# A change to a kernel

A Trainium2 kernel in raw Bass. Each change is traced through the code before it is run; then its result is given, and at the end why.

## The inputs

From the reference program:

~~~python
kernel_name = 'mk_adaln_d1_jaxref_r8_32c2e7'
~~~

The reference program's inputs, by name, type and shape:

~~~text
L0_attn_hidden_states: float32 [2, 1024, 256]
L0_attn_c_attn_w: float32 [256, 768]
L0_attn_c_attn_b: float32 [768]
L0_attn_c_proj_w: float32 [256, 256]
L0_attn_c_proj_b: float32 [256]
L0_attn_cam_gate: float32 [128]
L0_attn_cam_w0: float32 [1]
L0_attn_cam_w1: float32 [1]
L0_ffn_proj1: float32 [1024, 256]
L0_ffn_proj1_bias: float32 [1024]
L0_ffn_proj2: float32 [256, 1024]
L0_ffn_proj2_bias: float32 [256]
L0_ffn_gate_w: float32 [256, 8]
L0_c: float32 [2, 256]
L0_wmod: float32 [256, 1536]
~~~

## The kernel

This version passes the check below. Parts that the changes do not touch are left out, as marked.

~~~python
import concourse.bass as bass
from concourse import mybir
from contextlib import ExitStack
F32 = mybir.dt.float32
F32R = mybir.dt.float32r
ACT = mybir.ActivationFunctionType
ALU = mybir.AluOpType
AX = mybir.AxisListType
P = 128
B, S, E, H = 2, 1024, 256, 1024
DK = 128
EC, HC = E // P, H // P
T = S // P
HALF = 512
TH = HALF // P
QSCALE = 0.25
EPS = 1e-5
DEPTH = 0.5
NV = DK + E
UNITS = 2 * T
C_CT, C_BQ, C_BK, C_BVC, C_BV, C_GATE, C_B1, C_W0, C_W1 = 0, 4, 6, 8, 9, 11, 12, 20, 21
NCOLS = 22
def adaln_block_kernel(nc, x, cols, wmod, w_attn, wv_t, wp, rows, w1_t, w2_t, out):
    x_v = x.rearrange("b (t p) e -> p (b t) e", p=P)
# ... lines 25 to 27 left out
    with ctx:
        def sb(name, shape, dt=F32, scope=ctx):
            return scope.enter_context(nc.sbuf_tensor(name, shape, dt))
        def sem(name):
            return ctx.enter_context(nc.semaphore(name))
        x_all = sb("x_all", [P, B * T, E])
        ident = sb("ident", [P, P])
        cols_sb = sb("cols_sb", [P, NCOLS])
        exps = sb("exps", [P, EC * B + 1])
        sct = sb("sct", [P, EC, B])
        lw_arg = sb("lw_arg", [P, 1])
        lw_scaled = sb("lw_scaled", [P, 1])
        lw_scr = sb("lw_scr", [P, 1])
        bq_scaled = sb("bq_scaled", [P, EC])
        gate_bias = sb("gate_bias", [P, 1])
        minus_half = sb("minus_half", [P, TH])
        modc = sb("modc", [P, B, 8])
        gates = sb("gates", [P, B, 2, E])
        consts = sb("consts", [P, B, 2, E])
        wqk_hi, wqk_lo = (sb(f"wqk_{n}", [P, EC, 2 * E], F32R) for n in ("hi", "lo"))
        wv_hi, wv_lo = (sb(f"wv_{n}", [P, EC, NV], F32R) for n in ("hi", "lo"))
        w1_hi, w1_lo = (sb(f"w1_{n}", [P, EC, H], F32R) for n in ("hi", "lo"))
        w2_hi, w2_lo = (sb(f"w2_{n}", [P, HC, E], F32R) for n in ("hi", "lo"))
        bst = sb("bst", [P, T, 6])
        mv = sb("mv", [P, T, 2])
        ve = sb("ve", [P, T])
        rstd = sb("rstd", [P, T])
        xn = sb("xn", [P, TH, E])
        h32 = sb("h32", [P, 2, HALF])
        f32s = sb("f32s", [P, 3, HALF])
        q_hi, q_lo = (sb(f"q_{n}", [P, EC, S], F32R) for n in ("hi", "lo"))
        k_hi, k_lo = (sb(f"k_{n}", [P, EC, S], F32R) for n in ("hi", "lo"))
        v_hi, v_lo = (sb(f"v_{n}", [P, T, NV], F32R) for n in ("hi", "lo"))
# ... lines 61 to 70 left out
        ht_hi, ht_lo = (sb(f"ht_{n}", [P, EC, S], F32R) for n in ("hi", "lo"))
        with raw:
            wattn_raw = sb("wattn_raw", [P, EC, 3 * E], scope=raw)
            wvt_raw = sb("wvt_raw", [P, EC, E], scope=raw)
            wp_raw = sb("wp_raw", [P, EC, E], scope=raw)
            scb = sb("scb", [P, EC, B, P // B], scope=raw)
            bvb = sb("bvb", [P, EC, P], scope=raw)
# ... lines 78 to 81 left out
        pt_hi, pt_lo = (sb(f"pt_{n}", [P, 2, T, 2 * P], F32R) for n in ("hi", "lo"))
        gt_hi, gt_lo = (a[:, :, :, :].rearrange("p a t n -> p (a t n)")
                        .rearrange("p (h n) -> p h n", n=HALF) for a in (pt_hi, pt_lo))
        s_ps = [ctx.enter_context(nc.psum_tensor(f"s_ps{i}", [P, 2 * HALF], F32)) for i in range(2)]
        t_ps = [ctx.enter_context(nc.psum_tensor(f"t_ps{i}", [P, HALF], F32)) for i in range(2)]
        a_ps = [ctx.enter_context(nc.psum_tensor(f"a_ps{i}", [P, HALF], F32)) for i in range(2)]
        def s_bank(k):
            return s_ps[k // 2][:, (k % 2) * HALF:(k % 2 + 1) * HALF]
        def f(ap):
            return ap.bitcast(F32)
        cols_in, wmod1_in, wmod2_in, wqk_in, wv_in, wvt_in, wp_in, rows_in, w1_in, w2_in = (
            sem(n) for n in ("cols_in", "wmod1_in", "wmod2_in", "wqk_in", "wv_in", "wvt_in", "wp_in", "rows_in",
                             "w1_in", "w2_in"))
        x_in = [sem(f"x_in{i}") for i in range(2 * B)]
        const_ready, ident_ready, bias_ready, lw_ready, exps_ready, plus1_ready, recip_ready, sct_ready, silu_ready, \
            mod1_psum, mod2_psum, mod_copied, mod_ready, gate_psum, gate_copied, gates_spread, gate_abs, gate_sign, gate_floor, \
            wvp_psum, row_psum, row_added, const_other, consts_ready, wqk_hi_ready, wqk_lo_ready, \
# ... lines 99 to 109 left out
        bst_ready, mv_ready, ve_ready, rstd_ready = (
            [lsem(f"{name}{norm}_ready", 2) for norm in (1, 2)] for name in ("bst", "mv", "ve", "rstd"))
        xn_ready = lsem("xn_ready", 4)
        ht_psum = lsem("ht_psum", 8)
        h32_ready = lsem("h32_ready", 8)
        hhi_ready = lsem("hhi_ready", 8)
        hlo_ready = lsem("hlo_ready", 8)
        qk_psum = lsem("qk_psum", 8)
        qk32_ready = lsem("qk32_ready", 8)
        qkhi_ready = lsem("qkhi_ready", 8)
        qklo_ready = lsem("qklo_ready", 8)
        v_psum = lsem("v_psum", T)
# ... lines 122 to 149 left out
        def wait(eng, s, it, k):
            assert 1 <= k <= per[s]
            eng.wait_ge(s, it * per[s] + k)
        def mm3(o, st_hi, st_lo, mv_hi, mv_lo, first=True, last=True):
            nc.tensor.matmul(o, st_hi, mv_hi, start=first, stop=False)
            nc.tensor.matmul(o, st_hi, mv_lo, start=False, stop=False)
            return nc.tensor.matmul(o, st_lo, mv_hi, start=False, stop=last)
# ... lines 157 to 162 left out
        A_JOBS = [(0, "wvp", 0)]
# ... lines 164 to 168 left out
        A_READ_OUT = {"v": vlo_ready, "qk": qk32_ready, "ctx": tanh_ready, "pv": o1_ready, "f2": t2_ready,
                      "wvp": wv_lo_ready, "gate": gate_copied, "row": row_added}
        T_JOBS = []
        for b in range(B):
            if b == 0:
                T_JOBS += [(0, "mod", 0)]
            T_JOBS += [(b, "h", r) for r in range(4)]
            if b == 0:
                T_JOBS += [(0, "mod", 1)]
            T_JOBS += [(b, "p", n) for n in range(2 * UNITS)] + [(b, "h", r) for r in range(4, 8)]
        T_READ_OUT = {"h": h32_ready, "p": ptlo_ready, "mod": mod_copied}
        def a_bank(b, kind, k):
            return a_ps[A_JOBS.index((b, kind, k)) % 2]
        def t_bank(b, kind, k):
            return t_ps[T_JOBS.index((b, kind, k)) % 2]
        def read_out(jobs, signals, job):
            n = jobs.index(job)
            if n < 2:
                return None
            b, kind, k = jobs[n - 2]
            s = signals[kind]
            return s, b * per.get(s, 0) + k + 1
        def gelu_of(n):
            return prob[:, (n % 6) // 2, (n % 2) * HALF:(n % 2 + 1) * HALF]
        def own_half(b):
            return slice(b * P // B, (b + 1) * P // B)
        def other_half(b):
            return own_half(B - 1 - b)
        def add_result(eng, e, b, t):
            wait(eng, t2_ready, b, t + 1)
            wait(eng, x2c_ready, b, t + 1)
            xt = x_all[:, b * T + t, :]
            e.tensor_tensor(xt, xt, o1[:, t % 2, :], ALU.add).then_inc(y_ready, 1)
        QK_JOBS = [(0, 0), (2, 0), (2, 1), (0, 1), (1, 0), (3, 0), (1, 1), (3, 1)]
        block = ctx.enter_context(nc.Block())
        @block.sync
        def _(sp):
            def load_x(h):
                sp.dma_start(x_all[:, h * TH:(h + 1) * TH, :], x_v[:, h * TH:(h + 1) * TH, :]).then_inc(x_in[h], 16)
            wa = w_attn.rearrange("(c p) n -> p c n", p=P)
            wm = wmod.rearrange("(c p) n -> p c n", p=P)
            sp.dma_start(cols_sb[:, :], cols).then_inc(cols_in, 16)
            load_x(0)
            sp.dma_start(wmod1_raw[:, :, :], wm[:, :, 0:2 * E]).then_inc(wmod1_in, 16)
            sp.dma_start(wattn_raw[:, :, 0:2 * E], wa[:, :, 0:2 * E]).then_inc(wqk_in, 16)
            load_x(1)
            sp.dma_start(wvt_raw[:, :, :], wv_t.rearrange("(c p) n -> p c n", p=P)).then_inc(wvt_in, 16)
            sp.dma_start(wp_raw[:, :, :], wp.rearrange("(c p) n -> p c n", p=P)).then_inc(wp_in, 16)
            sp.dma_start(wattn_raw[:, :, 2 * E:3 * E], wa[:, :, 2 * E:3 * E]).then_inc(wv_in, 16)
            sp.dma_start(wmod2_raw[:, :, :], wm[:, :, 2 * E:6 * E]).then_inc(wmod2_in, 16)
            sp.dma_start(consts[:, 0, :, :].rearrange("p v n -> p (v n)"), rows.partition_broadcast(P))\
                .then_inc(rows_in, 16)
            load_x(2)
            load_x(3)
            sp.wait_ge(gate_floor, 2)
            for b in range(B):
                src = gate_own[own_half(b), :].rearrange("p (v n) -> p v n", v=2)
                for half in (own_half(b), other_half(b)):
                    sp.dma_start(gates[half, b, :, :], src).then_inc(gates_spread, 16)
            wait(sp, v_psum, 0, T)
            wait(sp, qk_psum, 0, 8)
            sp.dma_start(w1_raw[:, :, :], w1_t.rearrange("(c p) n -> p c n", p=P)).then_inc(w1_in, 16)
            sp.dma_start(w2_raw[:, :, :], w2_t.rearrange("(c p) n -> p c n", p=P)).then_inc(w2_in, 16)
            for b in range(B):
                for t in range(T):
                    wait(sp, y_ready, b, t + 1)
                    sp.dma_start(out_v[:, b * T + t, :], x_all[:, b * T + t, :]).then_inc(y_out, 16)
            sp.wait_ge(y_out, 16 * B * T)
        @block.gpsimd
        def _(pool):
            G = nc.gpsimd
            G.memset(ident[:, :], 0.0).then_inc(const_ready, 1)
            G.memset(minus_half[:, :], -0.5).then_inc(const_ready, 1)
            pool.wait_ge(const_ready, 2)
            G.affine_select(out=ident[:, :], in_=ident[:, :], compare_op=ALU.not_equal, fill=1.0,
                            base=0, pattern=[[-1, P]], channel_multiplier=1).then_inc(ident_ready, 1)
            def inv_std(b, n):
                h = slice((n % 2) * TH, (n % 2 + 1) * TH)
                wait(pool, ve_ready[n // 2], b, n % 2 + 1)
                G.tensor_tensor(rstd[:, h], ve[:, h], minus_half[:, :], ALU.pow).then_inc(rstd_ready[n // 2], 1)
            def divide_by_sum(b, u):
                wait(pool, rinv_ready, b, u + 1)
                G.tensor_scalar(prob[:, u % 3, :], prob[:, u % 3, :], rinv[:, u:u + 1], 1.0,
                                ALU.mult, ALU.mult).then_inc(pnorm_ready, 1)
            def split_ffn(n):
                src, hi, lo, arrived = (w1_raw, w1_hi, w1_lo, w1_in) if n < 4 else (w2_raw, w2_hi, w2_lo, w2_in)
# ... lines 255 to 274 left out
            def floor_gates():
# ... lines 276 to 280 left out
                G.tensor_scalar(gate_own, gate_own, 4.0, 0.5, ALU.mult, ALU.max).then_inc(gate_floor, 1)
                pool.wait_ge(gate_floor, 1)
                G.tensor_tensor(gate_own, gate_own, gate_sgn, ALU.mult).then_inc(gate_floor, 1)
            def finish_consts():
                pool.wait_ge(row_added, 1)
                pool.wait_ge(gates_spread, 16 * 2 * B)
                G.tensor_tensor(consts[:, 1, :, :], consts[:, 0, :, :], gates[:, 1, :, :], ALU.mult).then_inc(const_other, 1)
                pool.wait_ge(const_other, 1)
                G.tensor_tensor(consts[:, 0, :, :], consts[:, 0, :, :], gates[:, 0, :, :], ALU.mult).then_inc(consts_ready, 1)
            inv_std(0, 0)
            pool.wait_ge(wqk_hi_ready, 1)
            G.tensor_tensor(wqk_lo[:, :, :], wattn_raw[:, :, 0:2 * E], f(wqk_hi[:, :, :]), ALU.subtract)\
                .then_inc(wqk_lo_ready, 1)
            inv_std(0, 1)
            for b in range(B):
                for s in range(UNITS):
                    if s < T:
# ... lines 298 to 330 left out
        def _(act):
            A = nc.scalar.activation
            act.wait_ge(cols_in, 16)
            A(exps[:, 0:EC * B], cols_sb[:, C_CT:C_CT + EC * B], ACT.Exp, scale=-1.0).then_inc(exps_ready, 1)
            act.wait_ge(lw_ready, 1)
            A(exps[:, EC * B:EC * B + 1], lw_arg[:, :], ACT.Exp, scale=-1.0).then_inc(exps_ready, 1)
            act.wait_ge(wqk_in, 16)
            A(wqk_hi[:, :, :], wattn_raw[:, :, 0:2 * E], ACT.Copy).then_inc(wqk_hi_ready, 1)
            def affine(b, r):
                wait(act, ht_psum, b, r + 1)
                if r >= 2 or b:
                    act.wait_ge(hlo_ready, b * 8 + r - 1)
                act.wait_ge(mod_ready, 1 + r // 4)
                v = 4 * (r // 4) + r % 2
                A(h32[:, r % 2, :], t_bank(b, "h", r)[:, :], ACT.Identity,
                  scale=modc[:, b, v + 2:v + 3], bias=modc[:, b, v:v + 1]).then_inc(h32_ready, 1)
            def qk_bias(b, j):
                m, h = QK_JOBS[j]
                wait(act, qk_psum, b, j + 1)
                if j >= 3:
                    wait(act, qklo_ready, b, j - 2)
                src = s_bank(j) if j < 4 else a_bank(b, "qk", j)[:, :]
                if m < 2:
                    a = A(f32s[:, j % 3, :], src, ACT.Identity, scale=QSCALE, bias=bq_scaled[:, m:m + 1])
                else:
                    a = A(f32s[:, j % 3, :], src, ACT.Identity, bias=cols_sb[:, C_BK + m - 2:C_BK + m - 1])
                a.then_inc(qk32_ready, 1)
            def v_high(b, t):
                wait(act, v_psum, b, t + 1)
                A(v_hi[:, t, :], a_bank(b, "v", t)[:, 0:NV], ACT.Copy).then_inc(vhi_ready, 1)
            def prob_high(b, u):
                for g in range(2):
                    wait(act, t_psum, b, 2 * u + g + 1)
                    if b == 0 and u == 0:
                        act.wait_ge(wv_lo_ready, 1)
                    A(pt_hi[:, (u // 2) % 2, 4 * g:4 * g + 4, (u % 2) * P:(u % 2 + 1) * P],
                      t_bank(b, "p", 2 * u + g)[:, :].rearrange("p (t n) -> p t n", n=P),
                      ACT.Copy).then_inc(pthi_ready, 1)
            def softmax_exp(b, u):
                wait(act, nmax_ready, b, u + 1)
                if b and u < 3:
                    wait(act, glo_ready, b - 1, 2 * HC)
                if u >= 3:
                    wait(act, t_psum, b, 2 * (u - 2))
                A(prob[:, u % 3, :], s_ps[u % 2][:, :], ACT.Exp, bias=nmax[:, u:u + 1],
                  accum_out=rsum[:, u:u + 1]).then_inc(exp_ready, 1)
# ... lines 377 to 385 left out
            def gelu(b, n):
                wait(act, f1_psum, b, n + 1)
                if n >= 6:
                    wait(act, glo_ready, b, n - 5)
                A(gelu_of(n), s_bank(n % 4), ACT.Gelu,
                  bias=cols_sb[:, C_B1 + n % HC:C_B1 + n % HC + 1]).then_inc(gelu_ready, 1)
                wait(act, gelu_ready, b, n + 1)
                A(gt_hi[:, n % HC, :], gelu_of(n), ACT.Copy).then_inc(ghi_ready, 1)
            affine(0, 0)
            affine(0, 1)
            for b in range(B):
                if b == 0:
                    act.wait_ge(wv_in, 16)
                    A(wv_hi[:, :, 0:DK], wattn_raw[:, :, 2 * E:2 * E + DK], ACT.Copy)
                    act.wait_ge(wvp_psum, 1)
                    A(wv_hi[:, :, DK:NV], a_bank(0, "wvp", 0)[:, :].rearrange("p (c n) -> p c n", c=EC), ACT.Copy)\
                        .then_inc(wv_hi_ready, 1)
                    affine(0, 2)
                    affine(0, 3)
                for j in range(0 if b == 0 else 1, 4):
                    qk_bias(b, j)
                    if j >= 1:
                        v_high(b, j - 1)
                for s in range(UNITS + 2):
                    if s >= 2:
# ... lines 411 to 440 left out
        @block.vector
        def _(dve):
            V = nc.vector
            dve.wait_ge(cols_in, 16)
            V.tensor_scalar(lw_arg[:, :], cols_sb[:, C_W1:C_W1 + 1], DEPTH, cols_sb[:, C_W0:C_W0 + 1],
                            ALU.mult, ALU.add).then_inc(lw_ready, 1)
            V.tensor_scalar(bq_scaled[:, :], cols_sb[:, C_BQ:C_BQ + 2], QSCALE, None, ALU.mult)
            V.tensor_tensor(gate_bias[:, :], cols_sb[:, C_BVC:C_BVC + 1], cols_sb[:, C_GATE:C_GATE + 1], ALU.mult)
            V.tensor_copy(bvb[:, :, :], cols_sb[:, C_BV:C_BV + 2].rearrange("p (c a) -> p c a", a=1)
                          .to_broadcast([P, EC, P])).then_inc(bias_ready, 1)
            dve.wait_ge(exps_ready, 2)
            V.tensor_scalar(exps[:, :], exps[:, :], 1.0, None, ALU.add).then_inc(plus1_ready, 1)
            dve.wait_ge(plus1_ready, 1)
            V.reciprocal(exps[:, :], exps[:, :]).then_inc(recip_ready, 1)
            dve.wait_ge(recip_ready, 1)
            V.tensor_tensor(sct[:, :, :], cols_sb[:, C_CT:C_CT + EC * B].rearrange("p (c b) -> p c b", b=B),
                            exps[:, 0:EC * B].rearrange("p (c b) -> p c b", b=B), ALU.mult).then_inc(sct_ready, 1)
            V.tensor_scalar(lw_scaled[:, :], exps[:, EC * B:EC * B + 1], QSCALE, None, ALU.mult)
            dve.wait_ge(sct_ready, 1)
            V.tensor_copy(scb[:, :, :, :].rearrange("p c b n -> p (c b) n"),
                          sct[:, :, :].rearrange("p c b -> p (c b)").rearrange("p (m a) -> p m a", a=1)
                          .to_broadcast([P, EC * B, P // B])).then_inc(silu_ready, 1)
            def norm_stats(b, n):
                h = n % 2
                if n < 2:
                    dve.wait_ge(x_in[2 * b + h], 16)
                for t in range(h * TH, (h + 1) * TH):
                    if n >= 2:
                        wait(dve, x2_ready, b, t + 1)
                    last = V.bn_stats(bst[:, t, :], x_all[:, b * T + t, :])
                last.then_inc(bst_ready[n // 2], 1)
                wait(dve, bst_ready[n // 2], b, n % 2 + 1)
                for t in range(h * TH, (h + 1) * TH):
                    last = V.bn_aggr(mv[:, t, :], bst[:, t, :])
                last.then_inc(mv_ready[n // 2], 1)
                wait(dve, mv_ready[n // 2], b, n % 2 + 1)
                V.tensor_scalar(ve[:, h * TH:(h + 1) * TH], mv[:, h * TH:(h + 1) * TH, 1], EPS, None, ALU.add)\
                    .then_inc(ve_ready[n // 2], 1)
            def norm_apply(b, n):
                h = n % 2
                wait(dve, rstd_ready[n // 2], b, n % 2 + 1)
                if n or b:
                    dve.wait_ge(ht_psum, b * 8 + 2 * n)
                for t in range(TH):
                    j = h * TH + t
                    last = V.tensor_scalar(xn[:, t, :], x_all[:, b * T + j, :], mv[:, j, 0:1], rstd[:, j:j + 1],
                                           ALU.subtract, ALU.mult)
                last.then_inc(xn_ready, 1)
            def h_split(b, r):
                h, c = (r // 2) % 2, r % 2
                wait(dve, h32_ready, b, r + 1)
                if b == 0 and r == 4:
                    dve.wait_ge(wffn_lo, 8)
                dst = (slice(None), c, slice(h * HALF, (h + 1) * HALF))
                V.tensor_copy(ht_hi[dst], h32[:, r % 2, :]).then_inc(hhi_ready, 1)
                wait(dve, hhi_ready, b, r + 1)
                V.tensor_tensor(ht_lo[dst], h32[:, r % 2, :], f(ht_hi[dst]), ALU.subtract).then_inc(hlo_ready, 1)
            def qk_split(b, j):
                m, h = QK_JOBS[j]
                hi, lo = (q_hi, q_lo) if m < 2 else (k_hi, k_lo)
                dst = (slice(None), m % 2, slice(h * HALF, (h + 1) * HALF))
                wait(dve, qk32_ready, b, j + 1)
                V.tensor_copy(hi[dst], f32s[:, j % 3, :]).then_inc(qkhi_ready, 1)
                wait(dve, qkhi_ready, b, j + 1)
                V.tensor_tensor(lo[dst], f32s[:, j % 3, :], f(hi[dst]), ALU.subtract).then_inc(qklo_ready, 1)
            def v_low(b, t):
                wait(dve, vhi_ready, b, t + 1)
                V.tensor_tensor(v_lo[:, t, :], a_bank(b, "v", t)[:, 0:NV], f(v_hi[:, t, :]), ALU.subtract)\
                    .then_inc(vlo_ready, 1)
# ... lines 510 to 554 left out
            def mod_columns(n):
                dve.wait_ge((mod1_psum, mod2_psum)[n], 1)
                V.tensor_copy(modc[:, :, 4 * n:4 * n + 4],
                              t_bank(0, "mod", n)[:, 0:8].rearrange("p (b v) -> p b v", b=B)).then_inc(mod_copied, 1)
                dve.wait_ge(mod_copied, n + 1)
                c = modc[:, :, 4 * n + 2:4 * n + 4]
                V.tensor_scalar(c, c, 1.0, None, ALU.add).then_inc(mod_ready, 1)
            norm_stats(0, 0)
            norm_apply(0, 0)
            mod_columns(0)
            norm_stats(0, 1)
            h_split(0, 0)
            h_split(0, 1)
            norm_apply(0, 1)
            for b in range(B):
                if b == 0:
                    dve.wait_ge(wv_hi_ready, 1)
                    V.tensor_tensor(wv_lo[:, :, 0:DK], wattn_raw[:, :, 2 * E:2 * E + DK], f(wv_hi[:, :, 0:DK]), ALU.subtract)
                    V.tensor_tensor(wv_lo[:, :, DK:NV], a_bank(0, "wvp", 0)[:, :].rearrange("p (c n) -> p c n", c=EC),
                                    f(wv_hi[:, :, DK:NV]), ALU.subtract).then_inc(wv_lo_ready, 1)
                    h_split(0, 2)
                    h_split(0, 3)
                for j in range(0 if b == 0 else 1, 4):
                    qk_split(b, j)
                    if j >= 1:
                        v_low(b, j - 1)
                for s in range(UNITS + 2):
                    if s < UNITS:
# ... lines 583 to 647 left out
        def _(pe):
            M = nc.tensor.matmul
            def a_free(b, kind, k):
                if (w := read_out(A_JOBS, A_READ_OUT, (b, kind, k))) is not None:
                    pe.wait_ge(*w)
            def t_free(b, kind, k):
                if (w := read_out(T_JOBS, T_READ_OUT, (b, kind, k))) is not None:
                    pe.wait_ge(*w)
            def modulation(n):
                pe.wait_ge((wmod1_in, wmod2_in)[n], 16)
                pe.wait_ge(sct_ready, 1)
                t_free(0, "mod", n)
                o = t_bank(0, "mod", n)[:, 0:8].rearrange("p (b v) -> p b v", b=B)
                for v in range(4):
                    w, col = (wmod1_raw, v * P) if n == 0 else (wmod2_raw, E + v * P)
                    for k in range(EC):
                        last = M(o[:, :, v], w[:, k, col:col + P], sct[:, k, :], start=k == 0, stop=k == EC - 1)
                last.then_inc((mod1_psum, mod2_psum)[n], 1)
            def gate_rows():
                pe.wait_ge(wmod2_in, 16)
                pe.wait_ge(silu_ready, 1)
                a_free(0, "gate", 0)
                for v, col in enumerate((0, 3 * E)):
                    for k in range(EC):
                        last = M(a_bank(0, "gate", 0)[:, v * E:(v + 1) * E],
                                 scb[:, k, :, :].rearrange("p b n -> p (b n)"), wmod2_raw[:, k, col:col + E],
                                 start=k == 0, stop=k == EC - 1)
                last.then_inc(gate_psum, 1)
            def fold_projection():
                pe.wait_ge(wvt_in, 16)
                pe.wait_ge(wp_in, 16)
                o = a_bank(0, "wvp", 0)
                for m in range(EC):
                    for k in range(EC):
                        last = M(o[:, m * E:(m + 1) * E], wvt_raw[:, k, m * P:(m + 1) * P], wp_raw[:, k, :],
                                 start=k == 0, stop=k == EC - 1)
                last.then_inc(wvp_psum, 1)
            def bias_row():
                pe.wait_ge(bias_ready, 1)
# ... lines 687 to 690 left out
            def h_transpose(b, r):
                wait(pe, xn_ready, b, r // 2 + 1)
                t_free(b, "h", r)
                c = r % 2
                for t in range(TH):
                    last = nc.tensor.transpose(t_bank(b, "h", r)[:, t * P:(t + 1) * P], xn[:, t, c * P:(c + 1) * P],
                                               ident[:, :])
                last.then_inc(ht_psum, 1)
            def qk_project(b, j):
                m, h = QK_JOBS[j]
                if j < 4:
                    wait(pe, hlo_ready, b, 2 * h + 2)
                    if b:
                        wait(pe, gelu_ready, b - 1, 2 * HC - 3 + j)
                    o = s_bank(j)
                else:
                    a_free(b, "qk", j)
                    o = a_bank(b, "qk", j)[:, :]
                n = slice(h * HALF, (h + 1) * HALF)
                for k in range(EC):
                    last = mm3(o, wqk_hi[:, k, m * P:(m + 1) * P], wqk_lo[:, k, m * P:(m + 1) * P],
                               ht_hi[:, k, n], ht_lo[:, k, n], k == 0, k == EC - 1)
                last.then_inc(qk_psum, 1)
            def v_project(b, t):
                wait(pe, hlo_ready, b, 2 * (t // TH) + 2)
                a_free(b, "v", t)
                n = slice(t * P, (t + 1) * P)
                for k in range(EC):
                    last = mm3(a_bank(b, "v", t)[:, 0:NV], ht_hi[:, k, n], ht_lo[:, k, n], wv_hi[:, k, :],
                               wv_lo[:, k, :], k == 0, k == EC - 1)
                last.then_inc(v_psum, 1)
            def scores(b, u):
                n = slice((u % T) * P, (u % T + 1) * P)
                if u == 0:
                    wait(pe, qklo_ready, b, 3)
                if u == 2:
                    wait(pe, qklo_ready, b, 4)
                if u == 1:
                    wait(pe, qk32_ready, b, 4)
                if u >= 2:
                    wait(pe, exp_ready, b, u - 1)
                if u == T:
                    wait(pe, qklo_ready, b, 8)
                if u >= T and u % 2 == 0:
                    wait(pe, qplo_ready, b, (u - T) // 2 + 1)
# ... lines 736 to 782 left out
            def ffn_down(b, i, c0, c1):
# ... lines 784 to 786 left out
                for c in range(c0, c1):
                    if i % TH == 0:
                        wait(pe, glo_ready, b, (i // TH) * HC + c + 1)
                    last = mm3(a_bank(b, "f2", i)[:, 0:E], gt_hi[:, c, n], gt_lo[:, c, n], w2_hi[:, c, :],
                               w2_lo[:, c, :], c == 0, c == HC - 1)
                if c1 == HC:
                    last.then_inc(f2_psum, 1)
            modulation(0)
            pe.wait_ge(ident_ready, 1)
            h_transpose(0, 0)
            h_transpose(0, 1)
            fold_projection()
            pe.wait_ge(wqk_lo_ready, 1)
            qk_project(0, 0)
            h_transpose(0, 2)
            h_transpose(0, 3)
            for b in range(B):
                for j in range(1, 4):
                    qk_project(b, j)
                    if b == 0 and j == 1:
                        pe.wait_ge(wv_lo_ready, 1)
                    if j >= 1:
                        v_project(b, j - 1)
                for s in range(UNITS + 2):
                    if s < UNITS:
# ... lines 812 to 860 left out
def kernel(L0_attn_hidden_states, L0_attn_c_attn_w, L0_attn_c_attn_b, L0_attn_c_proj_w, L0_attn_c_proj_b,
# ... lines 862 to 873 left out
        np.broadcast_to(np.asarray(L0_attn_cam_w0), (P, 1)), np.broadcast_to(np.asarray(L0_attn_cam_w1), (P, 1))], axis=1)
# ... lines 875 to 888 left out
    args = [nc.dram_tensor(n, a.shape, mybir.dt.from_np(a.dtype), kind="ExternalInput").ap() for n, a in arrays.items()]
    out = nc.dram_tensor("out", (B, S, E), F32, kind="ExternalOutput").ap()
# ... lines 891 to 894 left out
~~~

## The check

Each version is built for the chip and then run in the instruction-level simulator with its race detector on. The run must end, and the outputs must be finite and agree with the reference within bounds. A version can fail by a data race, a semaphore race, a deadlock, NaN or inf, wrong values, a read of memory that it has not written, or a refusal by the build. The simulator fills memory that was never written with NaN and refuses most reads of bytes that still belong to an earlier tile.

## Change 1, to the kernel above

~~~diff
--- before.py
+++ after.py
@@ -92,7 +92,10 @@
         cols_in, wmod1_in, wmod2_in, wqk_in, wv_in, wvt_in, wp_in, rows_in, w1_in, w2_in = (
             sem(n) for n in ("cols_in", "wmod1_in", "wmod2_in", "wqk_in", "wv_in", "wvt_in", "wp_in", "rows_in",
                              "w1_in", "w2_in"))
-        x_in = [sem(f"x_in{i}") for i in range(2 * B)]
+        x_in = [sem(f"x_in{i}") for i in range(TH + 2)]
+        warm_ready, wv_raw_hi, wv_raw_lo = (sem(n) for n in ("warm_ready", "wv_raw_hi", "wv_raw_lo"))
+        bst_first, mv_first, ve_first, rstd_first, xn_first = (
+            sem(n) for n in ("bst_first", "mv_first", "ve_first", "rstd_first", "xn_first"))
         const_ready, ident_ready, bias_ready, lw_ready, exps_ready, plus1_ready, recip_ready, sct_ready, silu_ready, \
             mod1_psum, mod2_psum, mod_copied, mod_ready, gate_psum, gate_copied, gates_spread, gate_abs, gate_sign, gate_floor, \
             wvp_psum, row_psum, row_added, const_other, consts_ready, wqk_hi_ready, wqk_lo_ready, \
@@ -170,8 +173,6 @@
                       "wvp": wv_lo_ready, "gate": gate_copied, "row": row_added}
         T_JOBS = []
         for b in range(B):
-            if b == 0:
-                T_JOBS += [(0, "mod", 0)]
             T_JOBS += [(b, "h", r) for r in range(4)]
             if b == 0:
                 T_JOBS += [(0, "mod", 1)]
@@ -186,6 +187,8 @@
             if n < 2:
                 return None
             b, kind, k = jobs[n - 2]
+            if (b, kind) == (0, "h") and k < 4:
+                return hlo_ready, max(k + 1, 2)
             s = signals[kind]
             return s, b * per.get(s, 0) + k + 1
         def gelu_of(n):
@@ -203,23 +206,25 @@
         block = ctx.enter_context(nc.Block())
         @block.sync
         def _(sp):
-            def load_x(h):
-                sp.dma_start(x_all[:, h * TH:(h + 1) * TH, :], x_v[:, h * TH:(h + 1) * TH, :]).then_inc(x_in[h], 16)
+            def load_x(i, t, n):
+                sp.dma_start(x_all[:, t:t + n, :], x_v[:, t:t + n, :]).then_inc(x_in[i], 16)
             wa = w_attn.rearrange("(c p) n -> p c n", p=P)
             wm = wmod.rearrange("(c p) n -> p c n", p=P)
+            load_x(0, 0, 2)
             sp.dma_start(cols_sb[:, :], cols).then_inc(cols_in, 16)
-            load_x(0)
+            load_x(1, 2, 2)
             sp.dma_start(wmod1_raw[:, :, :], wm[:, :, 0:2 * E]).then_inc(wmod1_in, 16)
             sp.dma_start(wattn_raw[:, :, 0:2 * E], wa[:, :, 0:2 * E]).then_inc(wqk_in, 16)
-            load_x(1)
             sp.dma_start(wvt_raw[:, :, :], wv_t.rearrange("(c p) n -> p c n", p=P)).then_inc(wvt_in, 16)
             sp.dma_start(wp_raw[:, :, :], wp.rearrange("(c p) n -> p c n", p=P)).then_inc(wp_in, 16)
+            load_x(2, 4, 2)
+            load_x(3, 6, 2)
             sp.dma_start(wattn_raw[:, :, 2 * E:3 * E], wa[:, :, 2 * E:3 * E]).then_inc(wv_in, 16)
             sp.dma_start(wmod2_raw[:, :, :], wm[:, :, 2 * E:6 * E]).then_inc(wmod2_in, 16)
             sp.dma_start(consts[:, 0, :, :].rearrange("p v n -> p (v n)"), rows.partition_broadcast(P))\
                 .then_inc(rows_in, 16)
-            load_x(2)
-            load_x(3)
+            load_x(4, T, TH)
+            load_x(5, T + TH, TH)
             sp.wait_ge(gate_floor, 2)
             for b in range(B):
                 src = gate_own[own_half(b), :].rearrange("p (v n) -> p v n", v=2)
@@ -242,6 +247,29 @@
             pool.wait_ge(const_ready, 2)
             G.affine_select(out=ident[:, :], in_=ident[:, :], compare_op=ALU.not_equal, fill=1.0,
                             base=0, pattern=[[-1, P]], channel_multiplier=1).then_inc(ident_ready, 1)
+            pool.wait_ge(cols_in, 16)
+            G.tensor_scalar(lw_arg[:, :], cols_sb[:, C_W1:C_W1 + 1], DEPTH, cols_sb[:, C_W0:C_W0 + 1],
+                            ALU.mult, ALU.add).then_inc(lw_ready, 1)
+            G.tensor_scalar(bq_scaled[:, :], cols_sb[:, C_BQ:C_BQ + 2], QSCALE, 1.0, ALU.mult, ALU.mult)
+            G.tensor_tensor(gate_bias[:, :], cols_sb[:, C_BVC:C_BVC + 1], cols_sb[:, C_GATE:C_GATE + 1], ALU.mult)
+            pool.wait_ge(exps_ready, 2)
+            G.tensor_scalar(exps[:, :], exps[:, :], 1.0, 1.0, ALU.add, ALU.mult).then_inc(plus1_ready, 1)
+            pool.wait_ge(recip_ready, 1)
+            G.tensor_tensor(sct[:, :, :], cols_sb[:, C_CT:C_CT + EC * B].rearrange("p (c b) -> p c b", b=B),
+                            exps[:, 0:EC * B].rearrange("p (c b) -> p c b", b=B), ALU.mult).then_inc(sct_ready, 1)
+            G.tensor_scalar(lw_scaled[:, :], exps[:, EC * B:EC * B + 1], QSCALE, 1.0, ALU.mult, ALU.mult)
+            def inv_std_pair(h, g):
+                n = slice(h * TH + 2 * g, h * TH + 2 * g + 2)
+                pool.wait_ge(ve_ready[0] if g else ve_first, h + 1)
+                G.tensor_tensor(rstd[:, n], ve[:, n], minus_half[:, 0:2], ALU.pow)\
+                    .then_inc(rstd_ready[0] if g else rstd_first, 1)
+            def wqk_low(i):
+                pool.wait_ge(wqk_hi_ready, i + 1)
+                for k in range(EC):
+                    src, hi, lo = (a[:, k, :].rearrange("p (v m n) -> p v m n", m=EC, n=P)[:, :, i, :]
+                                   for a in (wattn_raw[:, :, 0:2 * E], wqk_hi, wqk_lo))
+                    last = G.tensor_tensor(lo, src, f(hi), ALU.subtract)
+                last.then_inc(wqk_lo_ready, 1)
             def inv_std(b, n):
                 h = slice((n % 2) * TH, (n % 2 + 1) * TH)
                 wait(pool, ve_ready[n // 2], b, n % 2 + 1)
@@ -287,11 +315,22 @@
                 G.tensor_tensor(consts[:, 1, :, :], consts[:, 0, :, :], gates[:, 1, :, :], ALU.mult).then_inc(const_other, 1)
                 pool.wait_ge(const_other, 1)
                 G.tensor_tensor(consts[:, 0, :, :], consts[:, 0, :, :], gates[:, 0, :, :], ALU.mult).then_inc(consts_ready, 1)
-            inv_std(0, 0)
-            pool.wait_ge(wqk_hi_ready, 1)
-            G.tensor_tensor(wqk_lo[:, :, :], wattn_raw[:, :, 0:2 * E], f(wqk_hi[:, :, :]), ALU.subtract)\
-                .then_inc(wqk_lo_ready, 1)
-            inv_std(0, 1)
+            inv_std_pair(0, 0)
+            inv_std_pair(0, 1)
+            wqk_low(0)
+            G.tensor_copy(bvb[:, :, :], cols_sb[:, C_BV:C_BV + 2].rearrange("p (c a) -> p c a", a=1)
+                          .to_broadcast([P, EC, P])).then_inc(bias_ready, 1)
+            pool.wait_ge(sct_ready, 1)
+            G.tensor_copy(scb[:, :, :, :].rearrange("p c b n -> p (c b) n"),
+                          sct[:, :, :].rearrange("p c b -> p (c b)").rearrange("p (m a) -> p m a", a=1)
+                          .to_broadcast([P, EC * B, P // B])).then_inc(silu_ready, 1)
+            pool.wait_ge(wv_raw_hi, 1)
+            G.tensor_tensor(wv_lo[:, :, 0:DK], wattn_raw[:, :, 2 * E:2 * E + DK], f(wv_hi[:, :, 0:DK]), ALU.subtract)\
+                .then_inc(wv_raw_lo, 1)
+            inv_std_pair(1, 0)
+            inv_std_pair(1, 1)
+            wait(pool, xn_ready, 0, 2)
+            wqk_low(1)
             for b in range(B):
                 for s in range(UNITS):
                     if s < T:
@@ -334,16 +373,29 @@
             A(exps[:, 0:EC * B], cols_sb[:, C_CT:C_CT + EC * B], ACT.Exp, scale=-1.0).then_inc(exps_ready, 1)
             act.wait_ge(lw_ready, 1)
             A(exps[:, EC * B:EC * B + 1], lw_arg[:, :], ACT.Exp, scale=-1.0).then_inc(exps_ready, 1)
-            act.wait_ge(wqk_in, 16)
-            A(wqk_hi[:, :, :], wattn_raw[:, :, 0:2 * E], ACT.Copy).then_inc(wqk_hi_ready, 1)
+            def wqk_high(i):
+                for k in range(EC):
+                    src, hi = (a[:, k, :].rearrange("p (v m n) -> p v m n", m=EC, n=P)[:, :, i, :]
+                               for a in (wattn_raw[:, :, 0:2 * E], wqk_hi))
+                    last = A(hi, src, ACT.Copy)
+                last.then_inc(wqk_hi_ready, 1)
             def affine(b, r):
                 wait(act, ht_psum, b, r + 1)
                 if r >= 2 or b:
-                    act.wait_ge(hlo_ready, b * 8 + r - 1)
+                    act.wait_ge(hlo_ready, max(b * 8 + r - 1, 2))
                 act.wait_ge(mod_ready, 1 + r // 4)
                 v = 4 * (r // 4) + r % 2
                 A(h32[:, r % 2, :], t_bank(b, "h", r)[:, :], ACT.Identity,
                   scale=modc[:, b, v + 2:v + 3], bias=modc[:, b, v:v + 1]).then_inc(h32_ready, 1)
+            def h_high(r):
+                if r == 1:
+                    wait(act, ht_psum, 0, 2)
+                    act.wait_ge(mod_ready, 1)
+                if r == 0:
+                    wait(act, h32_ready, 0, 1)
+                c, n = r % 2, slice(r // 2 * HALF, (r // 2 + 1) * HALF)
+                A(ht_hi[:, c, n], t_bank(0, "h", r)[:, :], ACT.Identity,
+                  scale=modc[:, 0, c + 2:c + 3], bias=modc[:, 0, c:c + 1]).then_inc(hhi_ready, 1)
             def qk_bias(b, j):
                 m, h = QK_JOBS[j]
                 wait(act, qk_psum, b, j + 1)
@@ -355,6 +407,11 @@
                 else:
                     a = A(f32s[:, j % 3, :], src, ACT.Identity, bias=cols_sb[:, C_BK + m - 2:C_BK + m - 1])
                 a.then_inc(qk32_ready, 1)
+            def qk_high(j):
+                m, h = QK_JOBS[j]
+                scale, bias = (QSCALE, bq_scaled[:, m:m + 1]) if m < 2 else (1.0, cols_sb[:, C_BK + m - 2:C_BK + m - 1])
+                A((q_hi if m < 2 else k_hi)[:, m % 2, h * HALF:(h + 1) * HALF], s_bank(j), ACT.Identity,
+                  scale=scale, bias=bias).then_inc(qkhi_ready, 1)
             def v_high(b, t):
                 wait(act, v_psum, b, t + 1)
                 A(v_hi[:, t, :], a_bank(b, "v", t)[:, 0:NV], ACT.Copy).then_inc(vhi_ready, 1)
@@ -363,6 +420,7 @@
                     wait(act, t_psum, b, 2 * u + g + 1)
                     if b == 0 and u == 0:
                         act.wait_ge(wv_lo_ready, 1)
+                        act.wait_ge(wqk_lo_ready, 2)
                     A(pt_hi[:, (u // 2) % 2, 4 * g:4 * g + 4, (u % 2) * P:(u % 2 + 1) * P],
                       t_bank(b, "p", 2 * u + g)[:, :].rearrange("p (t n) -> p t n", n=P),
                       ACT.Copy).then_inc(pthi_ready, 1)
@@ -391,20 +449,35 @@
                   bias=cols_sb[:, C_B1 + n % HC:C_B1 + n % HC + 1]).then_inc(gelu_ready, 1)
                 wait(act, gelu_ready, b, n + 1)
                 A(gt_hi[:, n % HC, :], gelu_of(n), ACT.Copy).then_inc(ghi_ready, 1)
-            affine(0, 0)
-            affine(0, 1)
+            act.wait_ge(wqk_in, 16)
+            wqk_high(0)
+            h_high(1)
+            h_high(0)
+            wqk_high(1)
+            act.wait_ge(wv_in, 16)
+            A(wv_hi[:, :, 0:DK], wattn_raw[:, :, 2 * E:2 * E + DK], ACT.Copy).then_inc(wv_raw_hi, 1)
+            act.wait_ge(wvp_psum, 1)
+            A(wv_hi[:, :, DK:NV], a_bank(0, "wvp", 0)[:, :].rearrange("p (c n) -> p c n", c=EC), ACT.Copy)\
+                .then_inc(wv_hi_ready, 1)
+            qk_bias(0, 0)
+            qk_high(0)
+            qk_bias(0, 1)
+            v_high(0, 0)
+            qk_high(1)
+            affine(0, 2)
+            affine(0, 3)
+            v_high(0, 1)
+            h_high(2)
+            h_high(3)
+            v_high(0, 2)
             for b in range(B):
                 if b == 0:
-                    act.wait_ge(wv_in, 16)
-                    A(wv_hi[:, :, 0:DK], wattn_raw[:, :, 2 * E:2 * E + DK], ACT.Copy)
-                    act.wait_ge(wvp_psum, 1)
-                    A(wv_hi[:, :, DK:NV], a_bank(0, "wvp", 0)[:, :].rearrange("p (c n) -> p c n", c=EC), ACT.Copy)\
-                        .then_inc(wv_hi_ready, 1)
-                    affine(0, 2)
-                    affine(0, 3)
-                for j in range(0 if b == 0 else 1, 4):
-                    qk_bias(b, j)
-                    if j >= 1:
+                    for j in range(2, 4):
+                        qk_bias(b, j)
+                        qk_high(j)
+                else:
+                    for j in range(1, 4):
+                        qk_bias(b, j)
                         v_high(b, j - 1)
                 for s in range(UNITS + 2):
                     if s >= 2:
@@ -441,29 +514,55 @@
         @block.vector
         def _(dve):
             V = nc.vector
-            dve.wait_ge(cols_in, 16)
-            V.tensor_scalar(lw_arg[:, :], cols_sb[:, C_W1:C_W1 + 1], DEPTH, cols_sb[:, C_W0:C_W0 + 1],
-                            ALU.mult, ALU.add).then_inc(lw_ready, 1)
-            V.tensor_scalar(bq_scaled[:, :], cols_sb[:, C_BQ:C_BQ + 2], QSCALE, None, ALU.mult)
-            V.tensor_tensor(gate_bias[:, :], cols_sb[:, C_BVC:C_BVC + 1], cols_sb[:, C_GATE:C_GATE + 1], ALU.mult)
-            V.tensor_copy(bvb[:, :, :], cols_sb[:, C_BV:C_BV + 2].rearrange("p (c a) -> p c a", a=1)
-                          .to_broadcast([P, EC, P])).then_inc(bias_ready, 1)
-            dve.wait_ge(exps_ready, 2)
-            V.tensor_scalar(exps[:, :], exps[:, :], 1.0, None, ALU.add).then_inc(plus1_ready, 1)
-            dve.wait_ge(plus1_ready, 1)
-            V.reciprocal(exps[:, :], exps[:, :]).then_inc(recip_ready, 1)
-            dve.wait_ge(recip_ready, 1)
-            V.tensor_tensor(sct[:, :, :], cols_sb[:, C_CT:C_CT + EC * B].rearrange("p (c b) -> p c b", b=B),
-                            exps[:, 0:EC * B].rearrange("p (c b) -> p c b", b=B), ALU.mult).then_inc(sct_ready, 1)
-            V.tensor_scalar(lw_scaled[:, :], exps[:, EC * B:EC * B + 1], QSCALE, None, ALU.mult)
-            dve.wait_ge(sct_ready, 1)
-            V.tensor_copy(scb[:, :, :, :].rearrange("p c b n -> p (c b) n"),
-                          sct[:, :, :].rearrange("p c b -> p (c b)").rearrange("p (m a) -> p m a", a=1)
-                          .to_broadcast([P, EC * B, P // B])).then_inc(silu_ready, 1)
+            V.memset(f32s[:, 0, :], 0.0).then_inc(warm_ready, 1)
+            def pair_stats(h, g):
+                t0 = h * TH + 2 * g
+                dve.wait_ge(x_in[2 * h + g], 16)
+                for t in range(t0, t0 + 2):
+                    last = V.bn_stats(bst[:, t, :], x_all[:, t, :])
+                last.then_inc(bst_ready[0] if g else bst_first, 1)
+                dve.wait_ge(bst_ready[0] if g else bst_first, h + 1)
+                for t in range(t0, t0 + 2):
+                    last = V.bn_aggr(mv[:, t, :], bst[:, t, :])
+                last.then_inc(mv_ready[0] if g else mv_first, 1)
+                if h == 0 and g == 0:
+                    dve.wait_ge(plus1_ready, 1)
+                    V.reciprocal(exps[:, :], exps[:, :]).then_inc(recip_ready, 1)
+                dve.wait_ge(mv_ready[0] if g else mv_first, h + 1)
+                V.tensor_scalar(ve[:, t0:t0 + 2], mv[:, t0:t0 + 2, 1], EPS, None, ALU.add)\
+                    .then_inc(ve_ready[0] if g else ve_first, 1)
+            def pair_norm(h, g):
+                t0 = h * TH + 2 * g
+                dve.wait_ge(rstd_ready[0] if g else rstd_first, h + 1)
+                if h and g == 0:
+                    dve.wait_ge(ht_psum, 2)
+                for t in range(t0, t0 + 2):
+                    last = V.tensor_scalar(xn[:, t % TH, :], x_all[:, t, :], mv[:, t, 0:1], rstd[:, t:t + 1],
+                                           ALU.subtract, ALU.mult)
+                last.then_inc(xn_ready if g else xn_first, 1)
+            def h_full(r):
+                wait(dve, ht_psum, 0, 2 if r else 1)
+                dve.wait_ge(mod_ready, 1)
+                if r:
+                    wait(dve, hhi_ready, 0, 1)
+                V.tensor_scalar(h32[:, r, :], t_bank(0, "h", r)[:, :], modc[:, 0, r + 2:r + 3], modc[:, 0, r:r + 1],
+                                ALU.mult, ALU.add).then_inc(h32_ready, 1)
+            def h_low(r):
+                wait(dve, h32_ready, 0, max(r + 1, 2))
+                wait(dve, hhi_ready, 0, (2, 1, 3, 4)[r])
+                dst = (slice(None), r % 2, slice(r // 2 * HALF, (r // 2 + 1) * HALF))
+                V.tensor_tensor(ht_lo[dst], h32[:, r % 2, :], f(ht_hi[dst]), ALU.subtract).then_inc(hlo_ready, 1)
+            def qk_low(j):
+                m, h = QK_JOBS[j]
+                hi, lo = (q_hi, q_lo) if m < 2 else (k_hi, k_lo)
+                dst = (slice(None), m % 2, slice(h * HALF, (h + 1) * HALF))
+                wait(dve, qk32_ready, 0, j + 1)
+                wait(dve, qkhi_ready, 0, j + 1)
+                V.tensor_tensor(lo[dst], f32s[:, j % 3, :], f(hi[dst]), ALU.subtract).then_inc(qklo_ready, 1)
             def norm_stats(b, n):
                 h = n % 2
                 if n < 2:
-                    dve.wait_ge(x_in[2 * b + h], 16)
+                    dve.wait_ge(x_in[TH + h], 16)
                 for t in range(h * TH, (h + 1) * TH):
                     if n >= 2:
                         wait(dve, x2_ready, b, t + 1)
@@ -555,28 +654,41 @@
             def mod_columns(n):
                 dve.wait_ge((mod1_psum, mod2_psum)[n], 1)
                 V.tensor_copy(modc[:, :, 4 * n:4 * n + 4],
-                              t_bank(0, "mod", n)[:, 0:8].rearrange("p (b v) -> p b v", b=B)).then_inc(mod_copied, 1)
+                              (t_bank(0, "mod", 1) if n else s_bank(3))[:, 0:8].rearrange("p (b v) -> p b v", b=B))\
+                    .then_inc(mod_copied, 1)
                 dve.wait_ge(mod_copied, n + 1)
                 c = modc[:, :, 4 * n + 2:4 * n + 4]
                 V.tensor_scalar(c, c, 1.0, None, ALU.add).then_inc(mod_ready, 1)
-            norm_stats(0, 0)
-            norm_apply(0, 0)
+            pair_stats(0, 0)
+            pair_stats(0, 1)
+            pair_norm(0, 0)
+            pair_norm(0, 1)
             mod_columns(0)
-            norm_stats(0, 1)
-            h_split(0, 0)
-            h_split(0, 1)
-            norm_apply(0, 1)
+            h_full(0)
+            h_full(1)
+            h_low(1)
+            h_low(0)
+            pair_stats(1, 0)
+            pair_stats(1, 1)
+            dve.wait_ge(wv_hi_ready, 1)
+            V.tensor_tensor(wv_lo[:, :, DK:NV], a_bank(0, "wvp", 0)[:, :].rearrange("p (c n) -> p c n", c=EC),
+                            f(wv_hi[:, :, DK:NV]), ALU.subtract).then_inc(wv_lo_ready, 1)
+            pair_norm(1, 0)
+            pair_norm(1, 1)
+            qk_low(0)
+            v_low(0, 0)
+            qk_low(1)
+            v_low(0, 1)
+            h_low(2)
+            h_low(3)
+            v_low(0, 2)
             for b in range(B):
                 if b == 0:
-                    dve.wait_ge(wv_hi_ready, 1)
-                    V.tensor_tensor(wv_lo[:, :, 0:DK], wattn_raw[:, :, 2 * E:2 * E + DK], f(wv_hi[:, :, 0:DK]), ALU.subtract)
-                    V.tensor_tensor(wv_lo[:, :, DK:NV], a_bank(0, "wvp", 0)[:, :].rearrange("p (c n) -> p c n", c=EC),
-                                    f(wv_hi[:, :, DK:NV]), ALU.subtract).then_inc(wv_lo_ready, 1)
-                    h_split(0, 2)
-                    h_split(0, 3)
-                for j in range(0 if b == 0 else 1, 4):
-                    qk_split(b, j)
-                    if j >= 1:
+                    qk_low(2)
+                    qk_low(3)
+                else:
+                    for j in range(1, 4):
+                        qk_split(b, j)
                         v_low(b, j - 1)
                 for s in range(UNITS + 2):
                     if s < UNITS:
@@ -656,8 +768,9 @@
             def modulation(n):
                 pe.wait_ge((wmod1_in, wmod2_in)[n], 16)
                 pe.wait_ge(sct_ready, 1)
-                t_free(0, "mod", n)
-                o = t_bank(0, "mod", n)[:, 0:8].rearrange("p (b v) -> p b v", b=B)
+                if n:
+                    t_free(0, "mod", n)
+                o = (t_bank(0, "mod", 1) if n else s_bank(3))[:, 0:8].rearrange("p (b v) -> p b v", b=B)
                 for v in range(4):
                     w, col = (wmod1_raw, v * P) if n == 0 else (wmod2_raw, E + v * P)
                     for k in range(EC):
@@ -673,6 +786,39 @@
                                  scb[:, k, :, :].rearrange("p b n -> p (b n)"), wmod2_raw[:, k, col:col + E],
                                  start=k == 0, stop=k == EC - 1)
                 last.then_inc(gate_psum, 1)
+            def warm_up(n):
+                pe.wait_ge(warm_ready, 1)
+                for _ in range(n):
+                    M(s_bank(2)[:, 0:2 * P], f32s[:, 0, 0:P], f32s[:, 0, 0:2 * P], start=True, stop=True)
+            def pair_transpose(g):
+                pe.wait_ge(xn_ready if g else xn_first, 1)
+                for r in range(EC):
+                    for t in range(2 * g, 2 * g + 2):
+                        last = nc.tensor.transpose(t_bank(0, "h", r)[:, t * P:(t + 1) * P],
+                                                   xn[:, t, r * P:(r + 1) * P], ident[:, :])
+                    if g:
+                        last.then_inc(ht_psum, 1)
+            def first_high():
+                n = slice(0, HALF)
+                wcol = [slice(QK_JOBS[j][0] * P, (QK_JOBS[j][0] + 1) * P) for j in range(2)]
+                pe.wait_ge(wqk_hi_ready, 1)
+                for k in (1, 0):
+                    wait(pe, hhi_ready, 0, 2 - k)
+                    for j in range(2):
+                        M(s_bank(j), wqk_hi[:, k, wcol[j]], ht_hi[:, k, n], start=k == 1, stop=False)
+                pe.wait_ge(wqk_lo_ready, 1)
+                for k in range(EC):
+                    for j in range(2):
+                        M(s_bank(j), wqk_lo[:, k, wcol[j]], ht_hi[:, k, n], start=False, stop=False)
+            def first_low():
+                n = slice(0, HALF)
+                for k in (1, 0):
+                    wait(pe, hlo_ready, 0, 2 - k)
+                    for j in range(2):
+                        m = QK_JOBS[j][0]
+                        last = M(s_bank(j), wqk_hi[:, k, m * P:(m + 1) * P], ht_lo[:, k, n], start=False, stop=k == 0)
+                        if k == 0:
+                            last.then_inc(qk_psum, 1)
             def fold_projection():
                 pe.wait_ge(wvt_in, 16)
                 pe.wait_ge(wp_in, 16)
@@ -702,15 +848,31 @@
                     wait(pe, hlo_ready, b, 2 * h + 2)
                     if b:
                         wait(pe, gelu_ready, b - 1, 2 * HC - 3 + j)
+                    elif j == 3:
+                        pe.wait_ge(mod_copied, 1)
                     o = s_bank(j)
                 else:
                     a_free(b, "qk", j)
+                    if b == 0 and j == 4:
+                        pe.wait_ge(wqk_lo_ready, 2)
                     o = a_bank(b, "qk", j)[:, :]
                 n = slice(h * HALF, (h + 1) * HALF)
                 for k in range(EC):
                     last = mm3(o, wqk_hi[:, k, m * P:(m + 1) * P], wqk_lo[:, k, m * P:(m + 1) * P],
                                ht_hi[:, k, n], ht_lo[:, k, n], k == 0, k == EC - 1)
                 last.then_inc(qk_psum, 1)
+            def first_value():
+                a_free(0, "v", 0)
+                n, o = slice(0, P), a_bank(0, "v", 0)[:, 0:NV]
+                pe.wait_ge(wv_hi_ready, 1)
+                for k in range(EC):
+                    M(o, ht_hi[:, k, n], wv_hi[:, k, :], start=k == 0, stop=False)
+                    M(o, ht_lo[:, k, n], wv_hi[:, k, :], start=False, stop=False)
+                pe.wait_ge(wv_raw_lo, 1)
+                pe.wait_ge(wv_lo_ready, 1)
+                for k in range(EC):
+                    last = M(o, ht_hi[:, k, n], wv_lo[:, k, :], start=False, stop=k == EC - 1)
+                last.then_inc(v_psum, 1)
             def v_project(b, t):
                 wait(pe, hlo_ready, b, 2 * (t // TH) + 2)
                 a_free(b, "v", t)
@@ -726,7 +888,7 @@
                 if u == 2:
                     wait(pe, qklo_ready, b, 4)
                 if u == 1:
-                    wait(pe, qk32_ready, b, 4)
+                    wait(pe, qk32_ready if b else qkhi_ready, b, 4)
                 if u >= 2:
                     wait(pe, exp_ready, b, u - 1)
                 if u == T:
@@ -791,21 +953,26 @@
                                w2_lo[:, c, :], c == 0, c == HC - 1)
                 if c1 == HC:
                     last.then_inc(f2_psum, 1)
+            warm_up(9)
             modulation(0)
             pe.wait_ge(ident_ready, 1)
-            h_transpose(0, 0)
-            h_transpose(0, 1)
+            pair_transpose(0)
+            pair_transpose(1)
+            first_high()
             fold_projection()
-            pe.wait_ge(wqk_lo_ready, 1)
-            qk_project(0, 0)
+            first_low()
+            first_value()
+            v_project(0, 1)
             h_transpose(0, 2)
             h_transpose(0, 3)
+            v_project(0, 2)
             for b in range(B):
-                for j in range(1, 4):
-                    qk_project(b, j)
-                    if b == 0 and j == 1:
-                        pe.wait_ge(wv_lo_ready, 1)
-                    if j >= 1:
+                if b == 0:
+                    qk_project(b, 2)
+                    qk_project(b, 3)
+                else:
+                    for j in range(1, 4):
+                        qk_project(b, j)
                         v_project(b, j - 1)
                 for s in range(UNITS + 2):
                     if s < UNITS:
~~~

### Trace

1. Hunks in order.
 - Semaphores: `x_in` grows to 6; `warm_ready`, `wv_raw_hi`, `wv_raw_lo` and five `*_first` are new.
 - `T_JOBS` loses `(0, "mod", 0)`; `read_out` returns `hlo_ready` for batch 0, h jobs 0..3.
 - Sync: x is loaded in pairs for tiles 0..7 and in fours for 8..15.
 - Pool takes lw_arg, bq_scaled, gate_bias, the +1, sct, lw_scaled, bvb, scb and wv_lo[0:DK]; wqk_lo is made in two parts.
 - ACT: `wqk_high`, `h_high`, `qk_high`; `prob_high` gains a wait; new prologue.
 - DVE: memset of f32s slot 0, pair statistics, `h_full`, `h_low`, `qk_low`; mod 0 is read from `s_bank(3)`.
 - PE: `warm_up`, `pair_transpose`, `first_high`, `first_low`, `first_value`; changed waits in `qk_project` and `scores`; new order.

2. T banks. Batch 0 is now h0..h3 at indices 0..3, mod1 at 4, p0 at 5, p1 at 6. Banks are h0:0, h1:1, h2:0, h3:1, mod1:0, p0:1. The waits are h2 and h3: hlo 2; mod1: hlo `max(3,2)`=3; p0: hlo 4; p1: `mod_copied` 2. Is hlo enough when two engines read each bank? `h_low(r)` waits for both h32 and hhi, so each value covers the ACT and the DVE read. h0 and h1 finish in swapped order, and both are given value 2, which absorbs the swap. For b=1, h0 looks back to (0,h,6), which is read only by `affine`; h32 7 is right there.

3. Statistics. `pair_stats(h,g)` waits x_in[2h+g], that is 0..3, and tiles 0-1, 2-3, 4-5, 6-7 match the loads. `norm_stats(1,n)` waits x_in[4+h], tiles 8-11 and 12-15. `bst_ready[0]` reaches 2 after batch 0, so `wait(...,1,1)`=3 stays right; mv, ve and rstd count alike. Each read-after-write on DVE has its semaphore. Rewriting xn 0,1 is held by `dve.wait_ge(ht_psum, 2)`, and PE raises that only after its g=1 transposes.

4. The exps chain. Pool waits `cols_in` and raises lw; ACT raises `exps_ready` to 2; Pool raises `plus1_ready`; DVE, inside `pair_stats(0,0)`, raises `recip_ready`; Pool raises sct. Could this stall? DVE needs only x_in[0] and its own semaphores before plus1. DVE dropped its `cols_in` wait, but its cols_sb reads have moved to Pool, which waits `cols_in`.

5. Results without an increment. bq_scaled is written on Pool with no semaphore, and ACT reads it in `qk_bias(0,0)` after qk_psum 1. PE raises that after `wqk_lo_ready` 1, which a later Pool instruction raises on all the same partitions. The Trainium skill's GPSIMD page says each core serves its own 16 partitions and completion joins all eight, so the later completion covers the earlier share. gate_bias and lw_scaled precede the same increment. Their readers are in left-out lines, and nothing is guessed about those.

6. Pool legality. All the moved operands are SBUF; sct, bvb and scb lie in SBUF. `divide_by_sum` already uses a pointer scalar on Pool. scb reads sct after `pool.wait_ge(sct_ready, 1)`. No Pool operand is PSUM, and the wvp subtraction stays on DVE.

7. wqk parts. The 512 columns viewed as (v=2, m=2, n=128) with i=0 give m=0 and m=2; i=1 gives 1 and 3. Jobs 0..3 use m=0,2,2,0, all in part 0. Job 4 is the first with m=1 and waits `wqk_lo_ready` 2, which follows `wqk_hi_ready` 2. `first_high` waits wqk_hi 1, then wqk_lo 1.

8. First h tiles. ACT `h_high(1)` waits ht_psum 2 and mod_ready 1 and reads bank 1; DVE `h_full(0)` reads bank 0. Then ACT `h_high(0)` waits h32 1 and DVE `h_full(1)` waits hhi 1. Can both engines meet in one bank? No: each changes bank only after the other's increment. `h_full(0)` may start at ht_psum 1 while PE writes t bank 1, another bank. `h_low` waits hhi (2,1,3,4)[r], matching ACT's order 1,0,2,3. ACT rounds scale and bias once and DVE perhaps twice, but lo is h32 minus hi, so hi+lo still gives h32.

9. Second h tiles. `affine(0,2)` waits hlo 2, freeing both h32 slots. `h_high(2)` and `h_high(3)` reread the banks on ACT itself, behind the ht_psum waits of the affines. mod1 needs hlo 3, so PE cannot overwrite h2 early.

10. Accumulation. In `first_high`, k=1 comes first with `start=k == 1`, on s_bank(0) and s_bank(1), separate 2 KiB banks. hi·hi, lo·hi and hi·lo are each added for both k. k=1 needs hhi 1, which is channel half 1, as written by `h_high(1)`. `first_low` raises qk_psum once per job, to 2. `first_value` starts at k=0 and adds all three products in one bank before v_psum 1.

11. S banks. Warm-up writes s_bank(2) from f32s slot 0, memset in full; ACT's rewrite of the slot waits qk_psum 1, after warm-up on PE. mod 0 sits in s_bank(3); `qk_project(0,3)` waits `mod_copied` 1 before its start. ACT now reads banks twice. scores u=0 waits qklo 3, covering qkhi 1..3. scores u=1 waits qkhi 4, ACT's last read of s_bank(3), which follows qk32 4.

12. Overlay. pt_hi may take the space of the raw scope. ACT waits wv_lo 1 and now `wqk_lo_ready` 2. Does that cover Pool's raw reads and writes? bvb, scb and wv_lo[0:DK] all precede `wqk_low(1)` on Pool. The wvt reads, and the wp reads of `fold_projection`, ended before wvp_psum. PE readers of scb and bvb are placed in partly left-out lines.

13. Counters with two incrementing engines. h32: DVE 1,2, then ACT 3,4 behind hlo 2. hhi: ACT 1..4, then DVE from 5 after `h_low(3)` waited 4. qkhi: ACT 1..4, then DVE from 5 after `qk_low(3)` waited 4. No threshold can be met by the wrong increment.

14. Deadlock walk.
 - PE: sct, xn_first 1, xn 1, hhi 1 and 2, wqk_lo 1, wvt/wp, hlo 1 and 2, wv_hi, wv_raw_lo, wv_lo, xn 2, vlo 1, hlo 4.
 - ACT: ht 2, mod 1, h32 1, wv_in, wvp, qk 1, qk 2, v 1, ht 3 and 4, v 2, v 3.
 - DVE after h_low(0): x_in 2 and 3, wv_hi, rstd_first 2, rstd 2, then qk_low(0), v_low 0, qk_low(1), v_low 1, h_low(2).
 - Pool: wv_raw_hi, ve_first 2, ve 2, xn 2.
 DVE's rstd_first 2 needs Pool past wv_raw_hi, which ACT raises after `h_high(0)`, and DVE has passed that already. v 3 needs vlo 1, which needs vhi 1, issued earlier on ACT. No cycle appears.

15. A banks. With wvp at index 0 and v0..v2 assumed next (lines left out), v1 reuses wvp's bank behind wv_lo 1 and v2 reuses v0's behind vlo 1. The relative order of A jobs on PE is unchanged.

16. Weighing. No fault was found in the printed lines. The riskiest new access is ACT's second read of s_bank(3) in `qk_high(3)` against scores u=1, closed by `wait(pe, qk32_ready if b else qkhi_ready, b, 4)`. Next is the pt_hi overlay, closed by `act.wait_ge(wqk_lo_ready, 2)`. The remaining risk lies in unseen readers of lw_scaled, gate_bias and bvb. The forecast is a pass.

Verdict before the run: it passes the check (chance of passing: 84 in 100).

### Result

The version passed the check.

## Why change 1 passed

A near version failed with a data race:

~~~text
PsumBankConflict: PSUM bank conflict (core 0): DVE READ(t_ps0) and the earlier Activation READ(t_ps0) both use PSUM bank 4, partitions 0-31, and nothing orders them: the earlier instruction is Activation instruction #5 and engine DVE is only synchronized with Activation instructions through #2.
Prior Instruction I-426 : ACT Activation wait:S[mod_ready]>=1 out=[dt.float32r@ht_hi_set:[[2048, 128], [1, 512]]] in=[dt.float32@t_ps0_set:[[512, 128], [1, 512]], dt.float32@modc_set:[[16, 128], [1, 1]], dt.float32@modc_set+2:[[16, 128], [1, 1]], 0] func=ActivationFunctionType.Identity  update:S[hhi_ready]++1
[cut]
~~~

From that version to this one:

~~~diff
--- before.py
+++ after.py
@@ -188,5 +188,7 @@
                 return None
             b, kind, k = jobs[n - 2]
-            s = hlo_ready if (b, kind) == (0, "h") and k < 4 else signals[kind]
+            if (b, kind) == (0, "h") and k < 4:
+                return hlo_ready, max(k + 1, 2)
+            s = signals[kind]
             return s, b * per.get(s, 0) + k + 1
         def gelu_of(n):
@@ -381,5 +383,5 @@
                 wait(act, ht_psum, b, r + 1)
                 if r >= 2 or b:
-                    act.wait_ge(hlo_ready, b * 8 + r - 1)
+                    act.wait_ge(hlo_ready, max(b * 8 + r - 1, 2))
                 act.wait_ge(mod_ready, 1 + r // 4)
                 v = 4 * (r // 4) + r % 2
@@ -387,7 +389,9 @@
                   scale=modc[:, b, v + 2:v + 3], bias=modc[:, b, v:v + 1]).then_inc(h32_ready, 1)
             def h_high(r):
-                if r < 2:
-                    wait(act, ht_psum, 0, r + 1)
+                if r == 1:
+                    wait(act, ht_psum, 0, 2)
                     act.wait_ge(mod_ready, 1)
+                if r == 0:
+                    wait(act, h32_ready, 0, 1)
                 c, n = r % 2, slice(r // 2 * HALF, (r // 2 + 1) * HALF)
                 A(ht_hi[:, c, n], t_bank(0, "h", r)[:, :], ACT.Identity,
@@ -448,6 +452,6 @@
             act.wait_ge(wqk_in, 16)
             wqk_high(0)
+            h_high(1)
             h_high(0)
-            h_high(1)
             wqk_high(1)
             act.wait_ge(wv_in, 16)
@@ -538,11 +542,13 @@
                 last.then_inc(xn_ready if g else xn_first, 1)
             def h_full(r):
-                wait(dve, ht_psum, 0, r + 1)
+                wait(dve, ht_psum, 0, 2 if r else 1)
                 dve.wait_ge(mod_ready, 1)
+                if r:
+                    wait(dve, hhi_ready, 0, 1)
                 V.tensor_scalar(h32[:, r, :], t_bank(0, "h", r)[:, :], modc[:, 0, r + 2:r + 3], modc[:, 0, r:r + 1],
                                 ALU.mult, ALU.add).then_inc(h32_ready, 1)
             def h_low(r):
-                wait(dve, h32_ready, 0, r + 1)
-                wait(dve, hhi_ready, 0, r + 1)
+                wait(dve, h32_ready, 0, max(r + 1, 2))
+                wait(dve, hhi_ready, 0, (2, 1, 3, 4)[r])
                 dst = (slice(None), r % 2, slice(r // 2 * HALF, (r // 2 + 1) * HALF))
                 V.tensor_tensor(ht_lo[dst], h32[:, r % 2, :], f(ht_hi[dst]), ALU.subtract).then_inc(hlo_ready, 1)
@@ -661,6 +667,6 @@
             h_full(0)
             h_full(1)
+            h_low(1)
             h_low(0)
-            h_low(1)
             pair_stats(1, 0)
             pair_stats(1, 1)
@@ -797,8 +803,8 @@
                 wcol = [slice(QK_JOBS[j][0] * P, (QK_JOBS[j][0] + 1) * P) for j in range(2)]
                 pe.wait_ge(wqk_hi_ready, 1)
-                for k in range(EC):
-                    wait(pe, hhi_ready, 0, k + 1)
+                for k in (1, 0):
+                    wait(pe, hhi_ready, 0, 2 - k)
                     for j in range(2):
-                        M(s_bank(j), wqk_hi[:, k, wcol[j]], ht_hi[:, k, n], start=k == 0, stop=False)
+                        M(s_bank(j), wqk_hi[:, k, wcol[j]], ht_hi[:, k, n], start=k == 1, stop=False)
                 pe.wait_ge(wqk_lo_ready, 1)
                 for k in range(EC):
@@ -807,10 +813,10 @@
             def first_low():
                 n = slice(0, HALF)
-                for k in range(EC):
-                    wait(pe, hlo_ready, 0, k + 1)
+                for k in (1, 0):
+                    wait(pe, hlo_ready, 0, 2 - k)
                     for j in range(2):
                         m = QK_JOBS[j][0]
-                        last = M(s_bank(j), wqk_hi[:, k, m * P:(m + 1) * P], ht_lo[:, k, n], start=False, stop=k == EC - 1)
-                        if k == EC - 1:
+                        last = M(s_bank(j), wqk_hi[:, k, m * P:(m + 1) * P], ht_lo[:, k, n], start=False, stop=k == 0)
+                        if k == 0:
                             last.then_inc(qk_psum, 1)
             def fold_projection():
~~~

It holds because ACT and DVE, which now both read each first h bank, take the banks crosswise. ACT issues `h_high(1)` first, on t bank 1, while DVE runs `h_full(0)` on bank 0. ACT enters bank 0 only after `wait(act, h32_ready, 0, 1)`, and DVE enters bank 1 only after `wait(dve, hhi_ready, 0, 1)`. Each increment sits on the read that must end first.

The near version lacked both waits and issued `h_high(0)` before `h_high(1)`. Both engines could then enter t_ps0 after ht_psum 1 and mod_ready 1. The message names I-426, an ACT read of t_ps0 that writes ht_hi, as ACT #5: two exps, two `wqk_high(0)` copies, then `h_high(0)`. DVE knew ACT only through #2, the exps, by way of `plus1_ready`. The DVE read is likely `h_full(0)`; the message prints no id for it.

The deciding rule, in the message and on the Trainium skill's PSUM page: two engines on one bank and quadrant must be ordered, reads against reads included.

The swap makes `h_high(1)` the source of hhi 1 and `h_low(1)` the source of hlo 1, so `max(k + 1, 2)`, the `max` in `affine`, and the (1, 0) loops in `first_high` and `first_low` follow from it. Runs with one of these missing: not run.

On a chip. No chip run of this version is shown, and a pass in the simulator leaves that open.

The trace in hindsight. The forecast was right. Step 8 decided it: it asked whether both engines can meet in one bank and closed that with the h32 1 and hhi 1 waits, the very waits the near version lacked. Step 2 closed the swapped finish with value 2. Step 16 ranked `qk_high(3)` against scores u=1 as riskiest, whereas the near run failed at the pair in step 8. Step 5 left the readers of lw_scaled and gate_bias open, step 12 the placing of the scb and bvb readers, and step 15 assumed the A job order; all rest on left-out lines. The pass settles these for the simulator's check only.

To carry over. When a change lets ScalarE and VectorE both read the same PSUM banks, check that a semaphore orders every same-bank pair, reads included. If the banks are taken crosswise, recheck every counter threshold and consumer loop that assumed the old finishing order.
